# A change to a kernel

A Trainium2 kernel in raw Bass. Each change is traced through the code before it is run; then its result is given, and at the end why.

## The inputs

The reference program's inputs, by name, type and shape:

~~~text
x: float32 [2, 2048, 512]
ctx_1024: float32 [2, 128, 512]
L0_attn_Wq: float32 [512, 512]
L0_attn_bq: float32 [512]
L0_attn_Wk: float32 [512, 512]
L0_attn_bk: float32 [512]
L0_attn_Wv: float32 [512, 512]
L0_attn_bv: float32 [512]
L0_attn_Wbeta: float32 [16, 512]
L0_attn_bbeta: float32 [16]
L0_attn_Wo: float32 [512, 512]
L0_attn_bo: float32 [512]
L0_attn_wq_conv: float32 [512, 4]
L0_attn_bq_conv: float32 [512]
L0_attn_wk_conv: float32 [512, 4]
L0_attn_bk_conv: float32 [512]
L0_attn_wv_conv: float32 [512, 4]
L0_attn_bv_conv: float32 [512]
L0_attn_norm_w: float32 [32]
L0_xattn_Wq: float32 [512, 1024]
L0_xattn_Wk: float32 [512, 1024]
L0_xattn_Wv: float32 [512, 1024]
L0_xattn_Wo: float32 [1024, 512]
L0_ffn_clip_x: float32 [1]
L0_ffn_clip_down: float32 [1]
L0_ffn_w_gate: float32 [1408, 512]
L0_ffn_w_up: float32 [1408, 512]
L0_ffn_w_down: float32 [512, 1408]
L1_attn_time_decay: float32 [512]
L1_attn_time_first: float32 [512]
L1_attn_time_mix_k: float32 [1, 1, 512]
L1_attn_time_mix_v: float32 [1, 1, 512]
L1_attn_time_mix_r: float32 [1, 1, 512]
L1_attn_W_k: float32 [512, 512]
L1_attn_W_v: float32 [512, 512]
L1_attn_W_r: float32 [512, 512]
L1_attn_W_o: float32 [512, 512]
L1_xattn_Wq: float32 [512, 512]
L1_xattn_bq: float32 [512]
L1_xattn_Wk: float32 [512, 512]
L1_xattn_bk: float32 [512]
L1_xattn_Wv: float32 [512, 512]
L1_xattn_bv: float32 [512]
L1_xattn_Wo: float32 [512, 512]
L1_xattn_bo: float32 [512]
L1_ffn_Wq: float32 [512, 512]
L1_ffn_routers: float32 [255, 512]
L1_ffn_leaf_keys: float32 [256, 512]
L1_ffn_leaf_values: float32 [256, 512]
L1_ffn_Wout_w: float32 [512, 512]
L1_ffn_Wout_b: float32 [512]
~~~

## The kernel

This version passes the check below. Parts that the changes do not touch are left out, as marked.

~~~python
import itertools
import math
from contextlib import ExitStack
import concourse.bass as bass
from concourse import mybir
P = 128
F32 = mybir.dt.float32
BF16 = mybir.dt.bfloat16
ALU = mybir.AluOpType
ACT = mybir.ActivationFunctionType
AX = mybir.AxisListType.X
B, S, D = 2, 2048, 512
KB = D // P
CTX = 128
# ... lines 15 to 17 left out
        self.index, self.parity, self.steps, self.lowest = index, parity, steps, lowest
    def back(self, k):
        return Tile(self.index - k, (self.parity - k) % 2, self.steps, self.lowest - k)
# ... lines 21 to 33 left out
def wait(eng, sem, n, per, plus):
    value = n.index * per + plus
    assert isinstance(value, int) or n.lowest * per + plus > 0, (n.lowest, per, plus)
    if not isinstance(value, int) or value > 0:
        eng.wait_ge(sem, value)
class Chain:
    def __init__(self, eng, sem, n, per):
        self.eng, self.sem, self.n, self.per, self.count = eng, sem, n, per, 0
    def did(self, instruction):
        self.count += 1
        instruction.then_inc(self.sem, 1)
    def settle(self):
        wait(self.eng, self.sem, self.n, self.per, self.count)
    def link(self, instruction):
        self.did(instruction)
        self.settle()
    def end(self):
        assert self.count == self.per, (self.count, self.per)
# ... lines 52 to 59 left out
    def sem(self, name):
        handle = self.nc.alloc_semaphore(f"{self.phase}_{name}")
        self.sems.append(handle)
        return handle
# ... lines 64 to 76 left out
class Norm:
    def __init__(self, m, name, rows, summed=None):
        self.rows, self.summed = rows, summed
# ... lines 80 to 84 left out
        self.done = m.sem(f"{name}_done")
        self.rooted = m.sem(f"{name}_rooted")
        self.passed = m.sem(f"{name}_passed")
        self.SUMMED = 0 if summed else rows
        self.MOMENTS, self.OPS = self.SUMMED + 2 * rows, self.SUMMED + 3 * rows
# ... lines 90 to 99 left out
    def statistics(self, dve, n, r):
        if self.summed:
            wait(dve, self.summed, n, self.rows, r + 1)
        else:
            wait(dve, self.done, n, self.OPS, r + 1)
# ... lines 105 to 107 left out
    def aggregate(self, dve, n, r):
        wait(dve, self.done, n, self.OPS, self.SUMMED + r + 1)
        dve.sem_inc(self.passed, 1)
# ... lines 111 to 121 left out
    def root(self, pool, n, eps, exponent):
        wait(pool, self.done, n, self.OPS, self.MOMENTS)
# ... lines 124 to 126 left out
class ScaledNorm(Norm):
    def __init__(self, m, name, rows, summed=None):
        super().__init__(m, name, rows, summed)
        self.shift = m.sbuf(f"{name}_shift", [P, rows])
        self.finished = m.sem(f"{name}_finished")
        self.OPS = self.SUMMED + 2 * rows
        self.ROOT_OPS = 4
    def root(self, pool, n, eps, exponent, zero):
        wait(pool, self.done, n, self.OPS, self.MOMENTS)
        wait(pool, self.finished, n, self.rows, 0)
# ... lines 137 to 144 left out
    def finish(self, act, n, r, target):
        wait(act, self.rooted, n, self.ROOT_OPS, self.ROOT_OPS)
# ... lines 147 to 152 stand in the diff
LANES = KB * B
QI = ITEMS // KB
TAPS = 4
RMS_EPS = 1e-6
def delta_rule_attention(nc, x_in, xT_in, weights, consts, x_out, xT_out):
# ... lines 158 to 160 left out
    with ExitStack() as ctx:
        m = Memory(nc, ctx, "delta")
        sb, ps, sem = m.sbuf, m.psum, m.sem
# ... lines 164 to 176 left out
        masks = sb("masks", [P, 2, DD])
# ... lines 178 to 180 left out
        x_sb = sb("x", [P, B, D])
# ... lines 182 to 185 left out
        beta = sb("beta", [P, 2, B * CHUNKS, DD])
        squares = sb("squares", [P, 2, ITEMS, DD])
        ss, root, r = sb("ss", [P, 2, ITEMS]), sb("root", [P, 2, ITEMS]), sb("r", [P, 2, ITEMS])
        rate, q_norm = sb("rate", [P, 2, ITEMS]), sb("q_norm", [P, 2, ITEMS])
        kqT = sb("kqT", [P, 2, 2, ITEMS, DD])
        k_tok = sb("k_tok", [P, 2, ITEMS, DD])
# ... lines 192 to 209 stand in the diff
        w_here = [sem(f"w{k}_here") for k in NAMES]
        xT_here = [sem(f"xT_here{i}") for i in range(2)]
        x_here, new_stored, newT_stored = sem("x_here"), sem("new_stored"), sem("newT_stored")
        projected, betas_made, kk_made, predicted, updated, stepped, read, summed, newT_made = (sem(k) for k in (
            "projected", "betas_made", "kk_made", "predicted", "updated", "stepped", "read", "summed", "newT_made"))
        lined, taps_made, beta_done, kq_kept, silued, squared, rooted, u_kept, o_squared, o_kept, o_rooted, newT_kept = (sem(k) for k in (
            "lined", "taps_made", "beta_done", "kq_kept", "silued", "squared", "rooted", "u_kept", "o_squared", "o_kept", "o_rooted", "newT_kept"))
        history, paired, rated, beta_masked, t_scaled, o_scaled, xb_done = (sem(k) for k in (
# ... lines 218 to 225 stand in the diff
        RMS_OPS, R_SUM = 6, 2
        W_LOADS = 4
        LOADS = 3
        x_view = x_in.rearrange("b t c -> t b c")
# ... lines 230 to 232 left out
        def heads():
            return [slice(h * DD, (h + 1) * DD) for h in range(HG)]
        def tokens(n):
            return bass.ds(n.index * P, P)
        def item(lane, c):
            return lane * CHUNKS + c
        def flat(x):
            return x.rearrange("p i d -> p (i d)")
# ... lines 241 to 250 left out
        with nc.Block() as block:
            @block.sync
            def _(sp):
                sp.wait_ge(ready, 2)
                sp.dma_start(beta_small[:], w["wbT"].rearrange("(k p) n -> p k n", p=P)).then_inc(beta_here, 16)
                with nc.allow_non_contiguous_dma(reason="columns of short vectors, once"):
                    for h in range(HG):
                        sp.dma_start(beta_b[h * DD:h * DD + KB], w["bb"].rearrange("(g h) -> g h", h=HG)[:, h:h + 1]).then_inc(beta_here, 16)
# ... lines 259 to 262 left out
                def load_weights():
                    for i, k in enumerate(NAMES):
                        sp.dma_start(wT[k][:], w[f"w{k}T"].rearrange("(k p) n -> p k n", p=P)).then_inc(w_here[i], 16)
                    sp.dma_start(masks[:], consts["chunk_masks"]).then_inc(loaded, 16)
# ... lines 267 to 269 left out
                    with nc.allow_non_contiguous_dma(reason="columns of short vectors, once"):
                        for h in range(HG):
                            sp.dma_start(norm_w[h * DD:(h + 1) * DD], w["norm_w"].rearrange("(d a) -> d a", a=1)).then_inc(out_here, 16)
                def step(n):
                    if n:
                        wait(sp, projected, n, len(GROUPS), -len(GROUPS))
                        sp.sem_inc(passed, 1)
                        for k in range(KB):
                            sp.dma_start(xT_sb[:, n.parity, k].rearrange("p (b t) -> p b t", b=B), xT_view[:, k, :, tokens(n)]).then_inc(xT_here[n.parity], 16)
                        if isinstance(n.index, int) and n.index == 0:
                            load_weights()
                    if t := n.back(2):
                        wait(sp, norm.done, t, norm.OPS, norm.SUMMED - norm.OPS)
                        sp.sem_inc(passed, 1)
                        sp.dma_start(x_sb[:], x_view[tokens(t)]).then_inc(x_here, 16)
                    if t := n.back(4):
                        wait(sp, newT_kept, t, B, B)
                        sp.sem_inc(passed, 1)
                        for k in range(KB):
                            sp.dma_start(xT_out_view[:, k, :, tokens(t)], newT[:, k]).then_inc(newT_stored, 16)
                        sp.dma_start(x_out_view[tokens(t)], new[:]).then_inc(new_stored, 16)
                pipelined(sp, STEPS, LAG + 1, step)
                sp.wait_ge(new_stored, 16 * STEPS)
                sp.wait_ge(newT_stored, 16 * KB * STEPS)
            @block.gpsimd
            def _(pool):
# ... lines 296 to 303 left out
                def copy_history(n, i):
# ... lines 305 to 309 left out
                    pool.sem_inc(passed, 1)
# ... lines 311 to 321 left out
                def mask_beta(n):
                    wait(pool, rated, n, 1, 1)
                    wait(pool, masked, n, MASK_OPS, 0)
                    if isinstance(n.index, int) and n.index == 0:
                        pool.wait_ge(loaded, 16 * LOADS)
                        pool.tensor_copy(weights_kq[:, :, 1], masks[:, 1].unsqueeze(1).to_broadcast([P, ITEMS, DD]))
# ... lines 328 to 334 stand in the diff
                    pool.tensor_tensor(o_tok[:], o_tok[:], o_r[:].unsqueeze(2).to_broadcast([P, ITEMS, DD]), ALU.mult).then_inc(o_scaled, 1)
                def add_bias(n):
                    wait(pool, x_here, n, 16, 16)
                    pool.tensor_tensor(x_sb[:], x_sb[:], bo_rep[:].unsqueeze(1).to_broadcast([P, B, D]), ALU.add).then_inc(xb_done, 1)
# ... lines 339 to 363 left out
            def _(pe):
                pe.wait_ge(ready, 5)
                def project(n, p):
                    if p == 0:
                        here(pe, xT_here, n, 16 * KB)
                        wait(pe, lined, n, len(GROUPS), 0)
                        for k in range(KB):
                            mm = pe.matmul(b_proj[:, 0, 0:B * P], beta_w[:, k], xT_sb[:, n.parity, k], start=k == 0, stop=k == KB - 1)
                        mm.then_inc(betas_made, 1)
                        return
                    i, g = GROUPS[p - 1]
                    if isinstance(n.index, int) and n.index == 0 and g == 0:
                        pe.wait_ge(w_here[i], 16 * W_LOADS)
                    wait(pe, lined, n, len(GROUPS), p - 2)
                    if p == 2:
                        wait(pe, beta_done, n, 2, 1)
                    for k in range(KB):
                        mm = pe.matmul(b_proj[:, p % 2, 0:B * P], wT[NAMES[i]][:, k, g * P:(g + 1) * P], xT_sb[:, n.parity, k], start=k == 0, stop=k == KB - 1)
# ... lines 382 to 388 stand in the diff
                        for h in heads():
                            mm = pe.matmul(cols[h, j], kqT[h, n.parity, 0, g * QI + j], kqT[h, n.parity, :, g * QI + j], start=True, stop=True)
                    mm.then_inc(kk_made, 1)
                def per_lane(side, lhsT, right):
                    cols = lanes(side)
                    pe.sem_inc(passed, 1)
                    for lane in range(LANES):
# ... lines 396 to 401 stand in the diff
                def update(n, c):
                    if c == 0:
                        wait(pe, t_scaled, n, 1, 1)
                    wait(pe, missed, n, CHUNKS, c + 1)
                    per_lane(1, lambda h, l: tT[h, item(l, c)], lambda h, l: missing[h, l]).then_inc(updated, 1)
# ... lines 407 to 409 left out
                def outputs(n, c):
                    if c == 0:
                        wait(pe, masked, n, MASK_OPS, MASK_OPS)
                        wait(pe, o_kept, n, 1, 0)
                    wait(pe, u_kept, n, CHUNKS, c + 1)
                    cols = b_read.rearrange("p r n -> p (r n)").rearrange("p (i x) -> p i x", i=ITEMS)
                    pe.sem_inc(passed, 1)
# ... lines 417 to 423 left out
                def project_out(n, b):
# ... lines 425 to 427 left out
                    if b:
                        wait(pe, norm.done, n, norm.OPS, b)
# ... lines 430 to 433 left out
                    mm.then_inc(summed, 1)
                def turn_new(n, b):
                    wait(pe, norm.finished, n, B, b + 1)
# ... lines 437 to 440 left out
                    for k in range(KB):
                        mm = pe.transpose(b_out[:, k * P:(k + 1) * P], new[:, b, k * P:(k + 1) * P], ident[:])
                    mm.then_inc(newT_made, 1)
                def step(n):
                    t1, t2, t3 = n.back(1), n.back(2), n.back(3)
                    if t2:
                        predict(t2, 0)
# ... lines 448 to 473 stand in the diff
                    if t3:
                        project_out(t3, 0)
                    if t2:
                        step_state(t2, 1)
                    if n:
                        project(n, 7)
                    if t2:
                        outputs(t2, 1)
                        predict(t2, 2)
                    if n:
                        project(n, 8)
# ... lines 485 to 513 left out
            def _(act):
                def keep(n, p):
                    if p == 0:
                        if isinstance(n.index, int) and n.index == 0:
                            act.wait_ge(beta_here, 16 * (1 + HG))
                        wait(act, betas_made, n, 1, 1)
                        wait(act, beta_turned, n, 1, 0)
                        act.activation(beta_T[:], b_proj[:, 0, 0:B * P], ACT.Tanh, bias=beta_b[:], scale=0.5).then_inc(beta_done, 1)
                        wait(act, beta_done, n, 2, 1)
                        act.activation(beta_T[:], beta_T[:], ACT.Identity, bias=two[:], scale=2.0).then_inc(beta_done, 1)
                        return
                    i, g = GROUPS[p - 1]
                    wait(act, projected, n, len(GROUPS), p)
                    if g == 0:
                        wait(act, history, n, 3, i + 1)
                    ln = line[:, i, g]
                    act.activation(ln[:, :, TAPS - 1:], b_proj[:, p % 2, 0:B * P].rearrange("p (b t) -> p b t", b=B), ACT.Identity,
                                   bias=proj_b[:, i, g:g + 1]).then_inc(lined, 1)
                    if g == 0:
                        wait(act, turned, n, TURN_OPS, i + 1 - TURN_OPS)
                        wait(act, joined, n, JOIN_OPS, 2 * (i - 2) + 2)
                    wait(act, lined, n, len(GROUPS), p)
                    act.activation(conv[:, i, g].rearrange("p (b t) -> p b t", b=B), ln[:, :, 0:P], ACT.Identity,
                                   bias=conv_b[:, i, g:g + 1], scale=conv_w[:, i, g, 0:1]).then_inc(taps_made, 1)
                    for j in range(1, TAPS):
                        act.activation(slot(n, i)[:, j - 1, g].rearrange("p (b t) -> p b t", b=B), ln[:, :, j:j + P], ACT.Copy,
                                       scale=conv_w[:, i, g, j:j + 1]).then_inc(taps_made, 1)
                def keep_kq(n, i):
                    wait(act, joined, n, JOIN_OPS, 2 * i + 2)
                    wait(act, read, n, CHUNKS, -CHUNKS)
                    act.activation(flat(kqT[:, n.parity, i]), conv[:, i].rearrange("p g n -> p (g n)"), ACT.Copy).then_inc(kq_kept, 1)
                def keep_new(n, b):
# ... lines 546 to 551 stand in the diff
                def gate(n):
                    wait(act, joined, n, JOIN_OPS, JOIN_OPS)
                    act.activation(conv[:, 2], conv[:, 2], ACT.Silu).then_inc(silued, 1)
                def square(n, i):
                    wait(act, turned, n, TURN_OPS, i + 1)
                    if i == 0:
                        wait(act, ss_made, n, SS_OPS, 1 - SS_OPS)
                    tokens_first = (k_tok[:, n.parity], squares[:, 1])[i]
                    act.activation(flat(squares[:, i]), flat(tokens_first), ACT.Square).then_inc(squared, 1)
                def take_root(n):
                    wait(act, ss_made, n, SS_OPS, SS_OPS)
                    wait(act, inverted, n, INVERT_OPS, 0)
                    act.activation(root[:], ss[:], ACT.Sqrt).then_inc(rooted, 1)
# ... lines 565 to 579 stand in the diff
                    if t1:
                        keep_kq(t1, 0)
                        keep_kq(t1, 1)
                        square(t1, 0)
                        square(t1, 1)
                    if n:
# ... lines 586 to 602 stand in the diff
                    if n:
                        keep(n, 5)
                        keep(n, 6)
                        keep(n, 7)
                    if t2:
                        keep_u(t2, 2)
                    if n:
                        keep(n, 8)
                        keep(n, 9)
                        keep(n, 10)
# ... lines 613 to 629 left out
            def _(dve):
# ... lines 631 to 653 left out
                def turn(n, i):
                    if i == 0:
                        wait(dve, joined, n, JOIN_OPS, 2)
                        wait(dve, stepped, n, CHUNKS, -CHUNKS)
                        to = k_tok[:, n.parity]
                    elif i == 1:
                        wait(dve, joined, n, JOIN_OPS, 4)
                        to = squares[:, 1]
                    else:
                        wait(dve, silued, n, 1, 1)
                        to = v_tok[:, n.parity]
                    dve.transpose(flat(to), conv[:, i].rearrange("p g n -> p (g n)")).then_inc(turned, 1)
# ... lines 666 to 673 left out
                def invert_norms(n):
# ... lines 675 to 679 left out
                    c.link(dve.scalar_tensor_tensor(r[:], r[:], 2 * RMS_EPS, root[:], ALU.add, ALU.add))
                    c.link(dve.tensor_tensor(r[:], r[:], r[:], ALU.mult))
                    dve.tensor_copy(q_norm[:, n.parity], r[:, 1])
                    c.did(dve.reciprocal(r[:, 0], r[:, 0]))
                    c.end()
                def mask(n, g):
# ... lines 686 to 688 left out
                    products = b_kk[:, g % 2].rearrange("p (i a t) -> p i a t", i=QI, a=2)
                    dve.tensor_tensor(masked_kq[:, n.parity, rows], products, weights_kq[:, rows], ALU.mult).then_inc(masked, 1)
# ... lines 691 to 718 stand in the diff
                    dve.transpose(beta[:, n.parity].rearrange("p x g -> p (x g)"), beta_T[:]).then_inc(beta_turned, 1)
                def miss(n, c):
                    wait(dve, predicted, n, CHUNKS, c + 1)
                    dve.tensor_tensor(missing[:], of_chunk(v_tok[:, n.parity], c), lanes(0), ALU.subtract).then_inc(missed, 1)
                def carry(n, c):
                    wait(dve, stepped, n, CHUNKS, c + 1)
                    dve.tensor_tensor(states[:, (c + 1) % CHUNKS], lanes(0), states[:, c], ALU.add).then_inc(carried, 1)
# ... lines 726 to 732 stand in the diff
                    c.count = R_SUM
                    wait(dve, o_rooted, n, 1, 1)
                    wait(dve, o_scaled, n, 1, 0)
                    c.link(dve.reciprocal(o_r[:], o_root[:]))
                    c.link(dve.tensor_tensor(o_r[:], o_r[:], o_ss[:], ALU.mult))
                    c.link(dve.tensor_tensor(o_r[:], o_r[:], o_root[:], ALU.add))
                    c.did(dve.reciprocal(o_r[:], o_r[:]))
                def turn_outputs(n):
                    wait(dve, o_scaled, n, 1, 1)
                    wait(dve, summed, n, B, 0)
# ... lines 743 to 751 stand in the diff
                    c.count = norm.SUMMED
                    norm.take_moments(dve, c, n)
                def step(n):
# ... lines 755 to 760 left out
                    if t2:
                        miss(t2, 0)
                    if t3:
                        rms_invert(t3)
                    if t1:
# ... lines 766 to 772 stand in the diff
                        join(t1, 5)
                    if t3:
# ... lines 775 to 816 stand in the diff
                    if t1:
                        from_systems(t1)
                pipelined(dve, STEPS, LAG, step)
CH = 16
CD = 64
PAIRS = CH // 2
# ... lines 823 to 825 left out
def context_attention(nc, x_in, xT_in, ctxT, weights, consts, x_out, xT_out, top_out):
# ... lines 827 to 830 left out
    with ExitStack() as ctx:
        m = Memory(nc, ctx, "ctxatt")
        sb, ps, sem = m.sbuf, m.psum, m.sem
# ... lines 834 to 843 left out
        x_sb = sb("x", [P, 2, B, D])
# ... lines 845 to 850 left out
        oT = sb("oT", [P, B, PAIRS, P])
        new = sb("new", [P, 2, B, D])
# ... lines 853 to 858 left out
        norm = Norm(m, "norm", B)
        xT_here = [sem(f"xT_here{i}") for i in range(2)]
        x_here = [sem(f"x_here{i}") for i in range(2)]
        new_stored = [sem(f"new_stored{i}") for i in range(2)]
# ... lines 863 to 867 left out
        passed = sem("passed")
        projected, scored, pT_made, attended, summed, newT_made = (sem(k) for k in (
# ... lines 870 to 874 left out
        x_view = x_in.rearrange("(b t) c -> t b c", b=B)
# ... lines 876 to 878 left out
        def tokens(n):
            return bass.ds(n.index * P, P)
        with nc.Block() as block:
            @block.sync
            def _(sp):
                sp.dma_start(cT[:], ctxT.rearrange("(k p) b n -> p k b n", p=P)).then_inc(ctx_here, 16)
                def load_weights():
                    for to, name, here_ in ((wq, "wq", wq_here), (wo, "wo", wo_here)):
                        sp.dma_start(to[:], w[name].rearrange("(k p) n -> p k n", p=P)).then_inc(here_, 16)
                    sp.dma_start(ident[:], consts["ident"]).then_inc(wo_here, 16)
                for to, name, here_ in ((wk, "wk", wk_here), (wv, "wv", wv_here)):
                    sp.dma_start(to[:], w[name].rearrange("(k p) n -> p k n", p=P)).then_inc(here_, 16)
                def step(n):
                    if n:
                        wait(sp, projected, n, PAIRS // 2, -PAIRS // 2)
                        sp.sem_inc(passed, 1)
                        for k in range(KB):
                            sp.dma_start(xT_sb[:, n.parity, k].rearrange("p (b t) -> p b t", b=B), xT_view[:, k, :, tokens(n)]).then_inc(xT_here[n.parity], 16)
                        if isinstance(n.index, int) and n.index == 0:
                            load_weights()
                    if t := n.back(LAG):
                        wait(sp, norm.done, t, norm.OPS, norm.OPS)
                        sp.sem_inc(passed, 1)
                        sp.dma_start(x_out_view[tokens(t)], new[:, t.parity]).then_inc(new_stored[t.parity], 16)
                    if t := n.back(1):
                        wait(sp, norm.done, t, norm.OPS, norm.SUMMED - 2 * norm.OPS)
                        sp.sem_inc(passed, 1)
                        sp.dma_start(x_sb[:, t.parity], x_view[tokens(t)]).then_inc(x_here[t.parity], 16)
# ... lines 907 to 928 left out
            def _(pe):
# ... lines 930 to 985 left out
                def project(n, b):
                    wait(pe, o_kept, n, UNITS, 2 * b + 2)
                    wait(pe, norm.done, n, norm.OPS, 1 if b else norm.SUMMED - norm.OPS)
                    for k in range(PAIRS):
                        mm = pe.matmul(b_o[:], oT[:, b, k, :], wo[:, k, :], start=k == 0, stop=k == PAIRS - 1)
                    mm.then_inc(summed, 1)
# ... lines 992 to 1052 left out
            def _(dve):
                def heads(x):
                    return x.rearrange("p (h n) -> p h n", n=CTX)
# ... lines 1056 to 1077 left out
                def add(n, b):
                    if b == 0:
                        here(dve, x_here, n, 16)
                    wait(dve, summed, n, B, b + 1)
                    dve.tensor_tensor(norm.y[:, b], b_o, x_sb[:, n.parity, b], ALU.add).then_inc(norm.done, 1)
# ... lines 1083 to 1094 left out
                def keep_keys_and_values():
# ... lines 1096 to 1099 left out
                    for i in range(1, KV_JOBS):
                        dve.wait_ge(kv_made, i + 1)
                        if i <= PAIRS:
                            to = kT[:, i - 1].rearrange("p b n -> p (b n)")
                        else:
                            to = v[:, (i - 1 - PAIRS) // 2, (i - 1 - PAIRS) % 2 * 512:((i - 1 - PAIRS) % 2 + 1) * 512]
# ... lines 1106 to 1129 left out
FT = 256
FCOLS = B * FT
FSTEPS = S // FT
FROWS = FCOLS // P
def quantised_feed_forward(nc, x_in, xT_in, top_in, weights, consts, h_dram, x_out, xT_out):
    w = weights
    with ExitStack() as ctx:
        m = Memory(nc, ctx, "ffn")
        sb, ps, sem = m.sbuf, m.psum, m.sem
# ... lines 1139 to 1157 left out
        with ExitStack() as ctx2:
# ... lines 1159 to 1180 left out
            x_here = [sem2(f"x_here{i}") for i in range(2)]
            stored = [sem2(f"stored{i}") for i in range(2)]
            passed = sem2("passed")
# ... lines 1184 to 1420 left out
        with ExitStack() as ctx2:
# ... lines 1422 to 1424 left out
            x_sb = sb2("x", [P, 2, FROWS, D])
            new = sb2("new", [P, 2, FROWS, D])
# ... lines 1427 to 1431 left out
            x_here = [sem2(f"x_here{i}") for i in range(2)]
            new_stored = [sem2(f"new_stored{i}") for i in range(2)]
            newT_stored = [sem2(f"newT_stored{i}") for i in range(2)]
            zeroed, zero_stored, passed = sem2("zeroed"), sem2("zero_stored"), sem2("passed")
            scaled, rounded, clipped, multiplied, weighed = (sem2(k) for k in ("scaled", "rounded", "clipped", "multiplied", "weighed"))
            newT_made, newT_kept = sem2("newT_made"), sem2("newT_kept")
            x_view = x_in.rearrange("(b s h p) c -> s p b h c", b=B, p=P, h=FT // P)
# ... lines 1439 to 1482 left out
                    def add(n):
                        here(pool, x_here, n, 16 * B)
                        for r in range(FROWS):
                            wait(pool, weighed, n, FROWS, r + 1)
                            pool.tensor_tensor(norm.y[:, r], norm.y[:, r], x_sb[:, n.parity, r], ALU.add).then_inc(added, 1)
# ... lines 1488 to 1573 left out
WT = P
WCOLS = B * WT
WSTEPS = S // WT
WROWS = WCOLS // P
QUADS = 2
UQ = KB // QUADS
# ... lines 1580 to 1584 left out
def decaying_average(nc, x_in, xT_in, weights, consts, x_out, xT_out):
    w = weights
    LAG = 3
    with ExitStack() as ctx:
        m = Memory(nc, ctx, "wkv")
        sb, ps, sem = m.sbuf, m.psum, m.sem
# ... lines 1591 to 1610 left out
        gate = sb("gate", [P, QUADS, UQ, B, WT])
        fresh = sb("fresh", [P, UQ, B, WT])
        over = sb("over", [P, QUADS, UQ, B, WT])
# ... lines 1614 to 1616 left out
        oT = sb("oT", [P, 2, KB, WCOLS])
        x_sb = sb("x", [P, 2, WROWS, D])
        new = sb("new", [P, 2, WROWS, D])
        newT = sb("newT", [P, KB, WROWS, P])
        norm = ScaledNorm(m, "norm", WROWS)
# ... lines 1622 to 1626 left out
        x_here = [sem(f"x_here{i}") for i in range(2)]
        newT_stored = sem("newT_stored")
        new_stored, passed = [sem(f"new_stored{i}") for i in range(2)], sem("passed")
        shared, mixed_done = sem("shared"), sem("mixed_done")
        k_made, v_made, r_made, projected, newT_made = (sem(k) for k in ("k_made", "v_made", "r_made", "projected", "newT_made"))
        key_kept, r_kept, gate_made, newT_kept = (sem(k) for k in ("key_kept", "r_kept", "gate_made", "newT_kept"))
        topped, led, rectified, weighed, ratioed = (sem(k) for k in ("topped", "led", "rectified", "weighed", "ratioed"))
        taken_made, summed, averaged = sem("taken_made"), sem("summed"), sem("averaged")
# ... lines 1635 to 1641 left out
        x_view = x_in.rearrange("(b t) c -> t b c", b=B)
# ... lines 1643 to 1647 left out
        def flat(x):
            return x.rearrange("p u b t -> p (u b t)")
# ... lines 1650 to 1653 left out
        with nc.Block() as block:
# ... lines 1655 to 1736 left out
            def _(pe):
                def project(n, q, i):
                    name, done = (("wkT", k_made), ("wvT", v_made), ("wrT", r_made))[i]
                    if isinstance(n.index, int) and n.index == 0 and q == 0 and i == 0:
                        pe.wait_ge(kvr_here, 16 * KVR_LOADS)
                    wait(pe, mixed_done, n, SHARES, (i + 1) * KB)
                    if i == 0:
                        wait(pe, key_kept, n, QUADS, q + 1 - QUADS)
                    elif i == 1:
                        wait(pe, averaged, n, QUADS * AVG_OPS, (q - QUADS) * AVG_OPS + FRESH)
                    else:
                        wait(pe, r_kept, n, QUADS, q + 1 - QUADS)
                    if q == 0 and i == K_BANK:
                        wait(pe, newT_kept, n, WROWS, 1 - 3 * WROWS)
                    if q == 0 and i == R_BANK:
                        wait(pe, newT_kept, n, WROWS, 2 - 3 * WROWS)
                    for j in range(UQ):
                        u = q * UQ + j
                        for k in range(KB):
                            mm = pe.matmul(bank(i, q)[:, j * WCOLS:(j + 1) * WCOLS], mats[name][:, k, u * P:(u + 1) * P],
                                           mixed[:, n.parity, i, k].rearrange("p b t -> p (b t)"), start=k == 0, stop=k == KB - 1)
                    mm.then_inc(done, 1)
# ... lines 1759 to 1880 left out
            def _(dve):
# ... lines 1882 to 1886 left out
                def mix_in(n, i, k):
                    wait(dve, shared, n, SHARES, i * KB + k + 1)
                    to = mixed[:, n.parity, i, k]
# ... lines 1890 to 1909 left out
                def average(n, q, op):
# ... lines 1911 to 1933 left out
                    else:
                        c.settle()
                        wait(dve, projected, n, WROWS, -WROWS)
                        to = oT[:, n.parity, q * UQ:(q + 1) * UQ].rearrange("p u n -> p (u n)")
                        c.did(dve.tensor_tensor(to, flat(over[:, q]), flat(quot[:]), ALU.mult))
                def add(n, r):
                    if r == 0:
                        here(dve, x_here, n, 16)
                    wait(dve, norm.finished, n, WROWS, r + 1 - WROWS)
                    wait(dve, projected, n, WROWS, r + 1)
                    dve.tensor_tensor(norm.y[:, r], banks[:, OUT_BANK + r], x_sb[:, n.parity, r], ALU.add).then_inc(norm.done, 1)
# ... lines 1945 to 2012 left out
LEAVES = 256
DEPTH = 8
# ... lines 2015 to 2020 left out
        sb, ps, sem = m.sbuf, m.psum, m.sem
# ... lines 2022 to 2039 left out
        cols = {k: sb(k, [P, KB]) for k in ("bk", "bv", "bq")}
# ... lines 2041 to 2047 left out
        x_sb = sb("x", [P, 2, B, D])
# ... lines 2049 to 2061 left out
        gate = sb("gate", [P, B, LEAVES])
# ... lines 2063 to 2068 left out
        x_here = [sem(f"x_here{i}") for i in range(2)]
# ... lines 2070 to 2078 left out
        x_view = x_in.rearrange("(b t) c -> t b c", b=B)
# ... lines 2080 to 2296 left out
                def heads(x):
                    return x.rearrange("p (h j) -> p h j", j=XJ)
# ... lines 2299 to 2407 left out
        heads = i["L0_xattn_Wq"].shape[1] // CD
# ... lines 2409 to 2438 left out
~~~

## The check

Each version is built for the chip and then run in the instruction-level simulator with its race detector on. The run must end, and the outputs must be finite and agree with the reference within bounds. A version can fail by a data race, a semaphore race, a deadlock, NaN or inf, wrong values, a read of memory that it has not written, or a refusal by the build. The simulator fills memory that was never written with NaN and refuses most reads of bytes that still belong to an earlier tile.

## Change 1, to the kernel above

~~~diff
--- before.py
+++ after.py
@@ -147,6 +147,8 @@
         act.activation(target, self.y[:, r], ACT.Identity, bias=self.shift[:, r:r + 1], scale=self.rstd[:, r:r + 1]).then_inc(self.finished, 1)
 DH = 16
 DD = D // DH
+HALF_DD = DD // 2
+BLOCK_STRIDE = HALF_DD * DD + HALF_DD
 HG = P // DD
 CHUNKS = P // DD
 ITEMS = KB * B * CHUNKS
@@ -192,18 +194,22 @@
         v_tok = sb("v_tok", [P, 2, ITEMS, DD])
         weights_kq = sb("weights_kq", [P, ITEMS, 2, DD])
         masked_kq = sb("masked_kq", [P, 2, ITEMS, 2, DD])
-        t_sys = sb("t_sys", [P, DD, DD])
+        t_pad = sb("t_pad", [P, 2 * BLOCK_STRIDE])
+        t_sys = t_pad[:, 0:DD * DD].rearrange("p (i j) -> p i j", i=DD)
+        blocks = t_pad[:].rearrange("p (k x) -> p k x", k=2)[:, :, 0:HALF_DD * DD].rearrange("p k (i j) -> p k i j", j=DD)
+        inverse = sb("inverse", [P, ITEMS, DD])
+        corner = sb("corner", [P, ITEMS, HALF_DD])
         tT = sb("tT", [P, ITEMS, DD])
         states = sb("states", [P, CHUNKS, LANES, DD])
         missing = sb("missing", [P, LANES, DD])
         u = sb("u", [P, ITEMS, DD])
         o_tok = sb("o_tok", [P, ITEMS, DD])
-        o_squares = sb("o_squares", [P, ITEMS, DD])
         o_ss, o_root, o_r = sb("o_ss", [P, ITEMS]), sb("o_root", [P, ITEMS]), sb("o_r", [P, ITEMS])
         oT = sb("oT", [P, KB, B * P])
-        new = sb("new", [P, B, D])
+        o_squares = oT[:].rearrange("p g (x d) -> p (g x) d", d=DD)
         newT = sb("newT", [P, KB, B, P])
         norm = ScaledNorm(m, "norm", B)
+        new = norm.y
         banks = ps("banks", [P, 8, 512])
         b_read, b_kk, b_state, b_out, b_proj = banks[:, 0:2], banks[:, 2:4], banks[:, 4], banks[:, 5], banks[:, 6:8]
         loaded, beta_here, out_here, ready, passed = (sem(k) for k in ("loaded", "beta_here", "out_here", "ready", "passed"))
@@ -218,8 +224,9 @@
             "history", "paired", "rated", "beta_masked", "t_scaled", "o_scaled", "xb_done"))
         joined, turned, ss_made, inverted, masked, systems, solved, beta_turned, missed, carried, rms, o_turned = (sem(k) for k in (
             "joined", "turned", "ss_made", "inverted", "masked", "systems", "solved", "beta_turned", "missed", "carried", "rms", "o_turned"))
-        SUBSTITUTION = 2 * (DD - 2)
-        TURN_OPS, MASK_OPS, SOLVE_OPS, JOIN_OPS = 3, KB, SUBSTITUTION + 2, 6
+        crossed, corner_kept, corner_made, joined_corner = (sem(k) for k in ("crossed", "corner_kept", "corner_made", "joined_corner"))
+        SUBSTITUTION = 2 * (HALF_DD - 2)
+        TURN_OPS, MASK_OPS, SOLVE_OPS, JOIN_OPS = 3, KB, SUBSTITUTION + 4, 6
         MADE = TAPS * KB
         TAP_OPS = 3 * MADE
         INVERT_OPS, SS_OPS = 5, 3
@@ -328,7 +335,7 @@
                     earlier = masks[:, 0].unsqueeze(1).to_broadcast([P, ITEMS, DD])
                     pool.tensor_tensor(weights_kq[:, :, 0], earlier, rate_of(n), ALU.mult).then_inc(beta_masked, 1)
                 def scale_t(n):
-                    wait(pool, solved, n, SOLVE_OPS, SOLVE_OPS)
+                    wait(pool, joined_corner, n, 1, 1)
                     pool.tensor_tensor(tT[:], tT[:], rate_of(n), ALU.mult).then_inc(t_scaled, 1)
                 def scale_outputs(n):
                     wait(pool, rms, n, RMS_OPS, RMS_OPS)
@@ -382,7 +389,14 @@
                     mm.then_inc(projected, 1)
                 def keys_keys(n, g):
                     wait(pe, kq_kept, n, 2, 2)
-                    wait(pe, masked, n, MASK_OPS, g - 1)
+                    if g < 2:
+                        wait(pe, masked, n, MASK_OPS, g - 1)
+                        if g == 1:
+                            wait(pe, joined_corner, n, 1, 0)
+                        else:
+                            wait(pe, corner_kept, n, 1, 0)
+                    else:
+                        wait(pe, masked, n, MASK_OPS, g - 1)
                     cols = b_kk[:, g % 2].rearrange("p (i x) -> p i x", i=QI)
                     pe.sem_inc(passed, 1)
                     for j in range(QI):
@@ -396,6 +410,22 @@
                         for h in heads():
                             mm = pe.matmul(cols[h, lane], lhsT(h, lane), right(h, lane), start=True, stop=True)
                     return mm
+                def cross(n):
+                    wait(pe, solved, n, SOLVE_OPS, SOLVE_OPS)
+                    cols = b_kk[:, 0].rearrange("p (i x) -> p i x", i=ITEMS)
+                    pe.sem_inc(passed, 1)
+                    for i in range(ITEMS):
+                        for h in heads():
+                            mm = pe.matmul(cols[h, i], masked_kq[h, n.parity, i, 0], tT[h, i, HALF_DD:], start=True, stop=True)
+                    mm.then_inc(crossed, 1)
+                def make_corner(n):
+                    wait(pe, corner_kept, n, 1, 1)
+                    cols = b_kk[:, 1].rearrange("p (i x) -> p i x", i=ITEMS)
+                    pe.sem_inc(passed, 1)
+                    for i in range(ITEMS):
+                        for h in heads():
+                            mm = pe.matmul(cols[h, i], inverse[h, i], corner[h, i], start=True, stop=True)
+                    mm.then_inc(corner_made, 1)
                 def predict(n, c):
                     wait(pe, carried, n, CHUNKS, c)
                     per_lane(0, lambda h, l: kqT[h, n.parity, 0, item(l, c)], lambda h, l: states[h, c, l]).then_inc(predicted, 1)
@@ -448,26 +478,33 @@
                     if n:
                         project(n, 0)
                         project(n, 1)
+                    if t2:
+                        cross(t2)
+                    if n:
                         project(n, 2)
                     if t2:
+                        make_corner(t2)
+                    if n:
+                        project(n, 3)
+                    if t1:
+                        keys_keys(t1, 0)
+                        keys_keys(t1, 1)
+                    if t2:
                         update(t2, 0)
                     if n:
-                        project(n, 3)
+                        project(n, 4)
                     if t2:
                         step_state(t2, 0)
+                    if t1:
+                        keys_keys(t1, 2)
+                    if t2:
                         outputs(t2, 0)
-                    if n:
-                        project(n, 4)
+                    if t1:
+                        keys_keys(t1, 3)
+                    if t2:
+                        predict(t2, 1)
+                    if n:
                         project(n, 5)
-                    if t1:
-                        keys_keys(t1, 0)
-                    if t2:
-                        predict(t2, 1)
-                    if t1:
-                        keys_keys(t1, 1)
-                        keys_keys(t1, 2)
-                        keys_keys(t1, 3)
-                    if n:
                         project(n, 6)
                     if t2:
                         update(t2, 1)
@@ -546,6 +583,9 @@
                     wait(act, newT_made, n, B, b + 1)
                     wait(act, newT_stored, n, 16 * KB, 0)
                     act.activation(newT[:, :, b], b_out.rearrange("p (k t) -> p k t", k=KB), ACT.Copy).then_inc(newT_kept, 1)
+                def keep_corner(n):
+                    wait(act, crossed, n, 1, 1)
+                    act.activation(flat(corner[:]), b_kk[:, 0], ACT.Copy).then_inc(corner_kept, 1)
                 def keep_u(n, c):
                     wait(act, updated, n, CHUNKS, c + 1)
                     act.activation(of_chunk(u[:], c), lanes(1), ACT.Copy).then_inc(u_kept, 1)
@@ -565,15 +605,14 @@
                 def keep_outputs(n):
                     wait(act, read, n, CHUNKS, CHUNKS)
                     wait(act, o_turned, n, 1, 0)
+                    wait(act, summed, n, B, 0)
                     cols = b_read.rearrange("p r n -> p (r n)")
-                    act.activation(flat(o_squares[:]), cols, ACT.Square).then_inc(o_squared, 1)
+                    act.activation(flat(o_squares), cols, ACT.Square).then_inc(o_squared, 1)
                     act.activation(flat(o_tok[:]), cols, ACT.Copy).then_inc(o_kept, 1)
                 def take_output_root(n):
                     wait(act, rms, n, RMS_OPS, R_SUM)
                     act.activation(o_root[:], o_ss[:], ACT.Sqrt).then_inc(o_rooted, 1)
                 def finish(n, b):
-                    wait(act, new_stored, n, 16, 0)
-                    wait(act, newT_made, n, B, 0)
                     norm.finish(act, n, b, new[:, b])
                 def step(n):
                     t1, t2, t3 = n.back(1), n.back(2), n.back(3)
@@ -586,17 +625,21 @@
                         keep(n, 0)
                     if t3:
                         take_output_root(t3)
+                    if t2:
+                        keep_corner(t2)
+                    if n:
+                        keep(n, 1)
                     if t1:
                         take_root(t1)
+                    if n:
+                        keep(n, 2)
+                    if t1:
+                        gate(t1)
+                    if n:
+                        keep(n, 3)
                     if t2:
                         keep_u(t2, 0)
                     if n:
-                        keep(n, 1)
-                    if t1:
-                        gate(t1)
-                    if n:
-                        keep(n, 2)
-                        keep(n, 3)
                         keep(n, 4)
                     if t2:
                         keep_u(t2, 1)
@@ -691,28 +734,36 @@
                 def to_systems(n):
                     wait(dve, masked, n, MASK_OPS, MASK_OPS)
                     wait(dve, solved, n, SOLVE_OPS, 0)
-                    dve.transpose(t_sys[:].rearrange("p i j -> p j i"), masked_kq[:, n.parity, :, 0].rearrange("p i s -> p s i")).then_inc(systems, 1)
+                    dve.transpose(t_sys.rearrange("p i j -> p j i"), masked_kq[:, n.parity, :, 0].rearrange("p i s -> p s i")).then_inc(systems, 1)
                     wait(dve, systems, n, 1, 1)
-                    Chain(dve, solved, n, SOLVE_OPS).did(dve.memset(t_sys[:].rearrange("p i j -> p (i j)")[:, 0::DD + 1], 1.0))
+                    c = Chain(dve, solved, n, SOLVE_OPS)
+                    c.did(dve.memset(t_sys[:, HALF_DD:, 0:HALF_DD], 0.0))
+                    c.did(dve.memset(t_pad[:, 0:DD * DD][:, 0::DD + 1], 1.0))
                 def substitute(n, k):
                     c = Chain(dve, solved, n, SOLVE_OPS)
-                    c.count = 1 + k
+                    c.count = 2 + k
                     c.settle()
                     j = k // 2 + 1
-                    rows = DD - 1 - j
-                    parts, to = flat(squares[:, 0])[:, 0:rows * j].rearrange("p (i c) -> p i c", i=rows), t_sys[:, j + 1:, 0:j]
+                    rows = HALF_DD - 1 - j
+                    parts = flat(squares[:, 0])[:, 0:2 * rows * j].rearrange("p (k i c) -> p k i c", k=2, i=rows)
+                    to, over = blocks[:, :, j + 1:, 0:j], [P, 2, rows, j]
                     if k % 2 == 0:
-                        c.did(dve.tensor_tensor(parts, t_sys[:, j + 1:, j:j + 1].to_broadcast([P, rows, j]),
-                                                t_sys[:, j:j + 1, 0:j].to_broadcast([P, rows, j]), ALU.mult))
+                        c.did(dve.tensor_tensor(parts, blocks[:, :, j + 1:, j:j + 1].to_broadcast(over), blocks[:, :, j:j + 1, 0:j].to_broadcast(over), ALU.mult))
                     else:
                         c.did(dve.tensor_tensor(to, to, parts, ALU.add))
                 def from_systems(n):
                     c = Chain(dve, solved, n, SOLVE_OPS)
-                    c.count = SOLVE_OPS - 1
+                    c.count = SOLVE_OPS - 2
                     c.settle()
                     wait(dve, updated, n, CHUNKS, 0)
-                    c.did(dve.transpose(tT[:].rearrange("p i t -> p t i"), t_sys[:]))
+                    c.did(dve.transpose(tT[:].rearrange("p i t -> p t i"), t_sys))
+                    c.did(dve.transpose(inverse[:].rearrange("p i s -> p s i"), t_sys.rearrange("p t s -> p s t")))
                     c.end()
+                def join_corner(n):
+                    wait(dve, corner_made, n, 1, 1)
+                    late = tT[:, :, HALF_DD:]
+                    products = b_kk[:, 1].rearrange("p (i x) -> p i x", i=ITEMS)
+                    dve.scalar_tensor_tensor(late, products, masks[:, 1, HALF_DD - 1:HALF_DD], late, ALU.mult, ALU.add).then_inc(joined_corner, 1)
                 def turn_beta(n):
                     wait(dve, beta_done, n, 2, 2)
                     wait(dve, rated, n, 1, -1)
@@ -726,7 +777,7 @@
                 def rms_sum(n):
                     c = Chain(dve, rms, n, RMS_OPS)
                     wait(dve, o_squared, n, 1, 1)
-                    c.link(dve.tensor_reduce(o_ss[:], o_squares[:], AX, ALU.add))
+                    c.link(dve.tensor_reduce(o_ss[:], o_squares, AX, ALU.add))
                     c.link(dve.scalar_tensor_tensor(o_ss[:], q_norm[:, n.parity], DD * RMS_EPS / 4, o_ss[:], ALU.mult, ALU.add))
                 def rms_invert(n):
                     c = Chain(dve, rms, n, RMS_OPS)
@@ -743,9 +794,10 @@
                     dve.transpose(oT[:].rearrange("p g n -> p (g n)"), flat(o_tok[:])).then_inc(o_turned, 1)
                 def add(n, b):
                     wait(dve, summed, n, B, b + 1)
-                    wait(dve, norm.finished, n, B, b + 1 - B)
                     if b == 0:
                         wait(dve, xb_done, n, 1, 1)
+                        wait(dve, new_stored, n, 16, 0)
+                        wait(dve, newT_made, n, B, 0)
                     dve.tensor_tensor(norm.y[:, b], b_out, x_sb[:, b], ALU.add).then_inc(norm.done, 1)
                 def moments(n):
                     c = Chain(dve, norm.done, n, norm.OPS)
@@ -766,7 +818,7 @@
                         sum_squares(t1, 0)
                         sum_squares(t1, 1)
                     if t2:
-                        carry(t2, 0)
+                        join_corner(t2)
                     if t1:
                         join(t1, 4)
                         invert_norms(t1)
@@ -775,42 +827,45 @@
                         turn_outputs(t3)
                     if n:
                         turn_beta(n)
-                    if t2:
-                        miss(t2, 1)
                     if t1:
                         mask(t1, 0)
                         mask(t1, 1)
+                    if t2:
+                        carry(t2, 0)
+                    if t1:
                         mask(t1, 2)
                         mask(t1, 3)
                         to_systems(t1)
+                    if t2:
+                        miss(t2, 1)
                     if isinstance(n.index, int) and n.index == 0:
                         scale_weights()
                     for k in range(SUBSTITUTION):
                         if t1:
                             substitute(t1, k)
-                        if t1 and k == 3:
+                        if t1 and k == 1:
                             turn(t1, 2)
+                        if t2 and k == 3:
+                            carry(t2, 1)
+                        if t3 and k == 4:
+                            add(t3, 0)
                         if t2 and k == 7:
-                            carry(t2, 1)
-                        if t3 and k == 9:
-                            add(t3, 0)
-                        if t2 and k == 15:
                             miss(t2, 2)
-                        if n and k == 18:
+                        if n and k == 8:
                             join(n, 0)
-                        if n and k == 22:
+                        if n and k == 10:
                             join(n, 1)
-                        if t2 and k == 25:
+                        if t2 and k == 13:
                             carry(t2, 2)
-                        if t3 and k == 30:
+                        if t3 and k == 14:
                             add(t3, 1)
-                        if t3 and k == 32:
+                        if t3 and k == 15:
                             moments(t3)
-                        if t2 and k == 36:
+                        if t2 and k == 18:
                             miss(t2, 3)
-                        if n and k == 44:
+                        if n and k == 20:
                             join(n, 2)
-                        if n and k == 50:
+                        if n and k == 24:
                             join(n, 3)
                     if t2:
                         carry(t2, 3)
~~~

### Trace

1. The diff, in order.
 - Constants: HALF_DD = 16, BLOCK_STRIDE = 528.
 - Buffers: `t_pad` of 1056 columns with views `t_sys` and `blocks`; new `inverse` and `corner`; `o_squares` becomes a view of `oT`; `new` becomes `norm.y`.
 - Semaphores: `crossed`, `corner_kept`, `corner_made`, `joined_corner`. SUBSTITUTION = 28, SOLVE_OPS = 32.
 - Pool: `scale_t` waits on `joined_corner`.
 - PE: `keys_keys` has extra waits, `cross` and `make_corner` use `b_kk` banks 0 and 1, and the step is reordered.
 - ACT: `keep_corner` is added, `keep_outputs` also waits on `summed`, `finish` loses its `new_stored` and `newT_made` waits, and the order changes.
 - DVE: block substitution, a second transpose and `join_corner` are added. `add` loses its `finished` wait and gains `new_stored` and `newT_made`. Positions of k move.

2. Geometry. DD = 32 and ITEMS = 32. Block 1 starts at 528 = 16*32 + 16, which is row 16, column 16. Its 512 columns end at 1040, inside 1056. For j < 16 only rows and columns of the lower diagonal block are touched. The last diagonal memset element is 31*33 = 1023, inside `0:DD * DD`. The tail of `t_pad` past 1023 lies in block 1, row 15, from column index 16 on, or past that block's end at 1040, and `0:j` with j at most 14 never reads it.

3. Counts. `to_systems` does 2, the substitutions 28 (`c.count = 2 + k`), and `from_systems` starts at 30 and does 2. So `c.end()` sees 32 = SOLVE_OPS. The two memsets are disjoint (lower-left corner against diagonal), and substitute 0 settles at 2. The k = 0 trip has j = 1, rows = 14; k = 14 has j = 8, rows = 7, 2*7*8 = 112 parts; k = 27 has j = 14, rows = 1. All are in shape.

4. Algebra. `tT[s, item, t]` holds T[t, s] and `inverse[t, item, s]` holds T[t, s], block diagonal. `cross` yields sum over k of M[k, s] T22[t, k]. `make_corner` yields, for s < 16, (T22 M21 T11)[t, s]. Rows s >= 16 hold other products and are multiplied by `masks[:, 1, HALF_DD - 1:HALF_DD]`. That column must be 1 for s <= 15 and 0 after; the constant is not printed, though its use as the query mask fits. Each output is 32 items * 16 = 512 fp32, one bank. `join_corner` has one PSUM input and SBUF for the rest, which VectorE may take.

5. Is `b_kk` shared safely? `cross(t2)` waits for all of `solved`, which follows every mask of that tile, so bank 0 is read out. `keep_corner` waits on `crossed`, and `make_corner` on `corner_kept`. `keys_keys(t1, 0)` waits for `corner_kept` >= t1's index, which counts t2's copy. `keys_keys(t1, 1)` waits for `joined_corner` likewise before writing bank 1. Heads write separate quadrants. Ordered.

6. Are `corner` and `inverse` rewritten too soon? `from_systems(t1)` is issued on DVE after `join_corner(t2)` waited for `corner_made`, so the matmul has read both. `keep_corner` for the next tile is behind that tile's `solved`. This suspicion closes on `wait(dve, corner_made, n, 1, 1)`.

7. Do the reordered recurrences block? DVE reaches `join_corner(t2)` after `rms_invert(t3)`. PE needs `beta_done` for `project(n, 2)`, which ACT supplies by `keep(n, 0)` ahead of `keep_corner`. `carry(t2, 0)` comes after masks 0 and 1, so `keys_keys(t1, 2)` can pass, and `predict(t2, 1)` has its carry. ACT's `keep(n, 1)` now precedes `take_root(t1)` and needs pool's `history`; the pool step order is left out, so that edge is undecided.

8. Now `new = norm.y`. `finish` writes `y` in place after the root, and both the store and `turn_new` read it. So the next `add` must wait for them, and the new lines are `wait(dve, new_stored, n, 16, 0)` and `wait(dve, newT_made, n, B, 0)`, with n being t3. Can the store these demand be issued by then?

9. The sync queue's step is printed in full. For index n it waits for projections and loads xT. Then `if t := n.back(2): wait(sp, norm.done, t, norm.OPS, norm.SUMMED - norm.OPS)`, then the x load. Only after that comes `if t := n.back(4)`, holding the `new_stored` DMA.
 ScaledNorm with rows = 2 and no `summed` gives SUMMED = 2, OPS = 2 + 4 = 6.

10. By hand at step 4, on sync: t = 2, value 2*6 + 2 - 6 = 8. `norm.done` gets 6 from tile 0, then one from each add of tile 1. Value 8 needs both adds of tile 1. Only then is tile 0 stored, bringing `new_stored` to 16.
 On DVE in step 4, t3 is tile 1. `add(t3, 0)` waits for `new_stored` >= 1*16 + 0 = 16, which is tile 0's store.

11. Could tile 0's store come from an earlier sync step? Steps 0 to 3 have `n.back(4)` below zero, so no. Could `norm.done` reach 8 otherwise? It stands at 6 after tile 0. The aggregates of tile 1 follow its adds on DVE, in `moments`, so none can arrive first. Sync issues its stream in order, and its wait blocks the later DMA.
 The cycle is: add(tile 1, 0) needs store(tile 0); the store sits behind a sync wait for add(tile 1, 0) and add(tile 1, 1).

12. Comparison with the removed lines: `finish` used to hold the `new_stored` wait, which came after the adds, so sync's wait could pass first. The move ahead of the adds is what closes the loop. The `newT_made` wait is harmless by itself: tile 0's turns need `finish` of tile 0, not its store or tile 1's adds.

13. Remaining place: `o_squares` over `oT`. `keep_outputs` now waits `summed` for n*B, so the earlier `project_out` reads are over. `turn_outputs` writes `oT` behind `rms_invert` and `o_scaled`, after the sum has read it. No fault appears there.

14. Weighing: the block inverse, its banks and its counts hold on the printed lines, apart from one unseen mask constant and the pool order. The wait in `add` against the sync queue's order is a certain cycle on every schedule, first met at step 4, before any output from tile 1. The run is expected to stop with DVE and sync waiting on each other.

Verdict before the run: it deadlocks (chance of passing: 3 in 100).

### Result

The version deadlocked.

~~~text
DeadlockException: Deadlock detected!
simulate(): machine quiescent with 7 timeline(s) still parked — deadlock:
  Core 0: DVE waits for SP, SP waits for DVE.
  The program has branches, so an instruction said to be still to come may never run.
  Core 0: DVE is stuck at I-9472 (EventSemaphore, just before kernel.py:801): delta_new_stored (Sem115) is 0 and must be >= 16. SP I-120 (DMACopy, kernel.py:297) would add 16, but comes 7 instructions after I-112, where SP is stuck; 7 more instructions would add to it.
  Core 0: SP is stuck at I-112 (EventSemaphore, just before kernel.py:291): delta_norm_done (Sem100) is 6 and must be >= 8. DVE I-9473 (TensorTensor, kernel.py:801) would add 1, but comes 1 instruction after I-9472, where DVE is stuck; 29 more instructions would add to it.
  Core 0: PE is stuck at I-4135 (EventSemaphore, just before kernel.py:411): delta_missed (Sem153) is 10 and must be >= 11. DVE I-9324 (TensorTensor, kernel.py:773) adds 1 on each pass of its loop, and DVE is stuck in that loop at I-9472; 15 more instructions would add to it.
  Core 0: ACT is stuck at I-8438 (Activation, kernel.py:591): delta_updated (Sem121) is 10 and must be >= 11. PE I-3704 (Matmult, kernel.py:411) adds 1 on each pass of its loop, and PE is stuck in that loop at I-4135; 15 more instructions would add to it.
  Core 0: PL is stuck at I-504 (TensorTensor, kernel.py:322): delta_taps_made (Sem127) is 220 and must be >= 224. ACT I-8347 (Activation, kernel.py:573) adds 1 on each pass of its loop, and ACT is stuck in that loop at I-8438; 95 more instructions would add to it.
~~~

## Trying a fix

Steps 9 to 11 found this cycle. DVE's `delta_new_stored`, 0 against 16, is the wait in `add` of tile 1; SP's `delta_norm_done`, 6 against 8, is the wait before tile 2's x load, queued ahead of tile 0's store. The store must come before that wait.

~~~diff
--- before.py
+++ after.py
@@ -286,8 +286,4 @@
                         if isinstance(n.index, int) and n.index == 0:
                             load_weights()
-                    if t := n.back(2):
-                        wait(sp, norm.done, t, norm.OPS, norm.SUMMED - norm.OPS)
-                        sp.sem_inc(passed, 1)
-                        sp.dma_start(x_sb[:], x_view[tokens(t)]).then_inc(x_here, 16)
                     if t := n.back(4):
                         wait(sp, newT_kept, t, B, B)
@@ -296,4 +292,8 @@
                             sp.dma_start(xT_out_view[:, k, :, tokens(t)], newT[:, k]).then_inc(newT_stored, 16)
                         sp.dma_start(x_out_view[tokens(t)], new[:]).then_inc(new_stored, 16)
+                    if t := n.back(2):
+                        wait(sp, norm.done, t, norm.OPS, norm.SUMMED - norm.OPS)
+                        sp.sem_inc(passed, 1)
+                        sp.dma_start(x_sb[:], x_view[tokens(t)]).then_inc(x_here, 16)
                 pipelined(sp, STEPS, LAG + 1, step)
                 sp.wait_ge(new_stored, 16 * STEPS)
~~~

At step 4 the store now waits only for `newT_kept` of tile 0, work that the compute engines likely finish in step 3. Tile 1's adds then get their 16, and the x load gets its 8. Counts and memory stay the same. The new risk is that the x load follows the store, so a left-out bias order could matter. Wrong values from the block inverse could also have been hidden, but the traced lines make that unlikely. Chance of passing: 85 in 100.

The patched version passed the check.

The run confirms that storing before the x load ends the deadlock; it was not run on a chip. The patch cures the fault and keeps `new = norm.y`. It gives up issuing tile 2's x load ahead of tile 0's store. "Now waits only for `newT_kept`" is false: the `projected` wait, at 3 * len(GROUPS) in step 4, also precedes the store. "Likely finish in step 3" guesses at left-out lines.

## Why change 1 failed

The rule comes from the code and the message: a wait blocks everything later in its own stream. Before the change `finish` held the `new_stored` wait on ACT, ahead of the write of `new` and not in DVE's stream ahead of the adds, so sync's order did no harm. A chip would hang too, since the Trainium skill's DMA page says a DMA's semaphore wait happens on the issuing sequencer before dispatch.

The trace in hindsight. The trace's verdict was right, by the true cause. Steps 9, 10 and 11 decide the case and hold: the sync order, the two values 8 and 16, and the exclusion of any earlier store. Recounted, 528, 1040, 112 and 32 also hold.

Step 4 rested on an unprinted mask constant, step 7 on the unprinted Pool order, and step 12's remark on `newT_made` on unprinted PE order. The patched version keeps all three pieces of code, so under this check those doubts are settled, as is the sharing of `b_kk` and of `oT` in steps 5 and 13. The trace named no second fault, and the run showed none.

To carry over. When a wait for a buffer's store moves ahead of work that other queues wait for, as it did here when two buffers were merged, read the storing queue's stream from the top: no wait placed before that store may need an increment that comes after the moved wait.
